# A change to a kernel

A Trainium2 kernel in Tile for eight cores. Each change is traced through the code before it is run; then its result is given, and at the end why.

## The inputs

From the reference program:

~~~python
kernel_name = 'mk_seq_postln_d1_jaxref_r8_03d467'
~~~

The reference program's inputs, by name, type and shape, before any split over the cores:

~~~text
L0_attn_x: bfloat16 [1, 2048, 128]
L0_attn_W_in: bfloat16 [784, 128]
L0_attn_dt_W: bfloat16 [16, 16]
L0_attn_dt_b: bfloat16 [16]
L0_attn_A_log: bfloat16 [16]
L0_attn_D_param: bfloat16 [16]
L0_attn_W_out: bfloat16 [128, 128]
L0_attn_norm_w: bfloat16 [128]
L0_ffn_keys: bfloat16 [16, 128]
L0_ffn_w1: bfloat16 [16, 512, 128]
L0_ffn_b1: bfloat16 [16, 512]
L0_ffn_w2: bfloat16 [16, 128, 512]
L0_ffn_b2: bfloat16 [16, 128]
L0_ffn_rw: bfloat16 [16, 128]
L0_ffn_rb: bfloat16 [16]
~~~

## The kernel

This version passes the check below.

~~~python
import math
import numpy as np
import ml_dtypes
from concourse import mybir
import concourse.bass as bass
BF = mybir.dt.bfloat16
F32 = mybir.dt.float32
ACTF = mybir.ActivationFunctionType
ALU = mybir.AluOpType
AX = mybir.AxisListType
SH = ("core_a", "core_b", "hbm")
def input_shard_spec():
    return {
        "L0_attn_x": (None, SH, None),
        "L0_ffn_w1": (SH, None, None),
        "L0_ffn_w2": (SH, None, None),
        "L0_ffn_b1": (SH, None),
    }
def _consts():
    k = np.arange(128)[:, None]
    t = np.arange(128)[None, :]
    same = (k // 64) == (t // 64)
    i64 = np.arange(64)[None, :]
    ident = (k == t).astype(np.float32)
    tst = (same & (k > t)).astype(np.float32)
    tst128 = (k > t).astype(np.float32)
    ublk = (same & (k <= t)).astype(np.float32)
    cent = ident - 1.0 / 128
    mneg = np.where(i64 < (k % 64), -30000.0, 0.0).astype(np.float32)
    tri = ((k % 64) <= i64).astype(np.float32)
    bd = ((k // 16) == (i64 // 8)).astype(np.float32)
    lo = (k[:, 0] < 64).astype(np.float32)
    on, ze = np.ones(128, np.float32), np.zeros(128, np.float32)
    ind = np.stack([lo, on, on, on, ze, ze, ze, lo, on, lo], 1)
    pres = ident.copy()
    pres[:, 127] = -1.0
    pres[127, :] = 0.0
    cb = np.concatenate([tst, tst128, ublk, cent, mneg, tri, bd, ind, pres], 1).astype(ml_dtypes.bfloat16)
    nh = np.full((128, 2), -0.5, np.float32)
    cf = np.concatenate([ident, nh], 1).astype(np.float32)
    return cb, cf
def kernel(tc, ins, outs):
    nc = tc.nc
    V, S, P, T = nc.vector, nc.scalar, nc.gpsimd, nc.tensor
    x_d, win_d, dtw_d = ins["L0_attn_x"], ins["L0_attn_W_in"], ins["L0_attn_dt_W"]
    cb_np, cf_np = _consts()
    cb_d = nc.inline_tensor(cb_np, name="cbk")
    cf_d = nc.inline_tensor(cf_np, name="cfk")
    G = [list(range(8))]
    pid = V.partition_id()
    C128 = 1.0 / math.sqrt(128.0)
    with tc.sbuf_pool(name="sb", bufs=1) as sb, tc.psum_pool(name="ps", bufs=1) as ps, \
            tc.sbuf_pool(name="sh", bufs=12) as shp, tc.manual_schedule():
        def st(shape, dt, name):
            return sb.tile(shape, dt, name=name)
        def bk(k, dt=F32):
            return ps.tile([128, 512 if dt == F32 else 1024], dt, name="b%d" % k, tag="b%d" % k)
        xb = st([128, 2, 128], BF, "xb")
        wn = st([128, 6, 128], BF, "wn")
        wl = st([16, 128], BF, "wl")
        dtw = st([16, 16], BF, "dtw")
        cb = st([128, 842], BF, "cb")
        cf = st([128, 130], F32, "cf")
        wo = st([128, 128], BF, "wo")
        dtb = st([128, 16], BF, "dtb")
        al = st([128, 16], BF, "al")
        dpar = st([128, 16], BF, "dpar")
        nw = st([128, 1], BF, "nw")
        keys = st([16, 128], BF, "keys")
        rw = st([16, 128], BF, "rw")
        rb = st([16, 1], BF, "rb")
        b2 = st([16, 128], BF, "b2")
        w1n = st([128, 2, 512], BF, "w1n")
        w2n = st([128, 2, 512], BF, "w2n")
        b1 = st([128, 2, 4], BF, "b1")
        ident = st([128, 128], BF, "ident")
        ones = st([128, 512], BF, "ones")
        wall = st([128, 2, 8, 1024], BF, "wall")
        wmine = st([128, 2, 1024], BF, "wmine")
        rx = st([128, 9, 18], F32, "rx")
        tx = st([128, 18], F32, "tx")
        gout = st([64, 2, 8, 256], BF, "gout")
        fin = st([128, 256], BF, "fin")
        u1 = st([128, 2, 132], F32, "u1")
        acc = st([128, 2, 132], F32, "acc")
        xpf = st([128, 2, 128], F32, "xpf")
        wTe = st([128, 256], BF, "wTe")
        wTo = st([128, 256], BF, "wTo")
        nc.sync.dma_start(out=xb[:], in_=x_d[0].rearrange("(t p) d -> p t d", p=128))
        nc.sync.dma_start(out=dtw[:], in_=dtw_d[:, :])
        P.dma_start(out=wl[:], in_=win_d[768:784])
        nc.sync.dma_start(out=wn[:, 0:4], in_=win_d[0:512].rearrange("(p t) d -> p t d", t=4))
        V.memset(ones[:], 1.0)
        V.memset(dtb[:], 0.0)
        V.memset(al[:], 0.0)
        V.memset(dpar[:], 0.0)
        P.dma_start(out=dtb[0:1, :], in_=ins["L0_attn_dt_b"][:].unsqueeze(0))
        P.dma_start(out=al[0:1, :], in_=ins["L0_attn_A_log"][:].unsqueeze(0))
        P.memset(ident[:], 0.0)
        P.affine_select(out=ident[:], in_=ident[:], compare_op=ALU.not_equal, fill=1.0, base=0, pattern=[[-1, 128]], channel_multiplier=1)
        P.dma_start(out=dpar[0:1, :], in_=ins["L0_attn_D_param"][:].unsqueeze(0))
        nc.sync.dma_start(out=cb[:], in_=cb_d[:, :])
        nc.sync.dma_start(out=keys[:], in_=ins["L0_ffn_keys"][:, :])
        nc.sync.dma_start(out=rw[:], in_=ins["L0_ffn_rw"][:, :])
        nc.sync.dma_start(out=wn[:, 4:6], in_=win_d[512:768].rearrange("(t p) d -> p t d", p=128))
        nc.sync.dma_start(out=w1n[:], in_=ins["L0_ffn_w1"].rearrange("e (p t) d -> p e (t d)", p=128))
        nc.sync.dma_start(out=b1[:], in_=ins["L0_ffn_b1"].rearrange("e (p t) -> p e t", p=128))
        nc.sync.dma_start(out=w2n[:], in_=ins["L0_ffn_w2"].rearrange("e d f -> d e f"))
        nc.sync.dma_start(out=nw[:], in_=ins["L0_attn_norm_w"][:].unsqueeze(1))
        nc.sync.dma_start(out=wo[:], in_=ins["L0_attn_W_out"][:, :])
        nc.sync.dma_start(out=rb[:], in_=ins["L0_ffn_rb"][:].unsqueeze(1))
        nc.sync.dma_start(out=cf[:], in_=cf_d[:, :])
        nc.sync.dma_start(out=b2[:], in_=ins["L0_ffn_b2"][:, :])
        S.preload_act_table_set("natural_log_exp_and_others")
        tst, tst128, ublk, cent = (cb[:, 128 * j:128 * (j + 1)] for j in range(4))
        mneg, tri, bdm = (cb[:, 512 + 64 * j:512 + 64 * (j + 1)] for j in range(3))
        ind = [cb[:, 704 + 5 * t:709 + 5 * t] for t in range(2)]
        identf, pres = cf[:, 0:128], cb[:, 714:842]
        nhalf = cf[:, 128:130]
        V.memset(wTe[:], 0.0)
        V.memset(wTo[:], 0.0)
        V.memset(rx[:, 0, :], 0.0)
        step = st([128, 17], F32, "step")
        V.memset(step[:, 0:9], 1.0)
        V.memset(step[:, 9:17], 0.0)
        before = st([128, 9], F32, "before")
        after = st([128, 9], F32, "after")
        V.tensor_copy(before[:], step[:, bass.ds(8 - pid, 9)])
        V.tensor_scalar(after[:], before[:], -1.0, 1.0, ALU.mult, ALU.add)
        V.memset(u1[:, :, 128:129], math.sqrt(128e-5))
        V.memset(xpf[:, :, 127:128], 1.0)
        epsr = st([1, 132], F32, "epsr")
        V.memset(epsr[:, 0:128], 1.0)
        V.memset(epsr[:, 128:129], math.sqrt(128e-6))
        def busy(t_, n, w=128):
            for _ in range(n):
                T.matmul(t_[:, 0:w], ones[:, 0:128], ones[:, 0:w], start=True, stop=True)
        scr = bk(6)
        busy(scr, 4, 512)
        xt2 = bk(2, BF)
        T.transpose(xt2[:16, 0:16], dtw[:], ident[:16, :16])
        dtwT = st([16, 16], BF, "dtwT")
        V.tensor_copy(dtwT[:], xt2[:16, 0:16])
        xt = bk(0, BF)
        for t in range(2):
            T.transpose(xt[:, 128 * t:128 * (t + 1)], xb[:, t, :], ident[:])
        xT = st([128, 256], BF, "xT")
        V.tensor_copy(xT[:], xt[:, 0:256])
        dp = bk(3)
        T.matmul(dp[:, 0:16], wl[:], dtwT[:], start=True, stop=True)
        wdt = st([128, 16], BF, "wdt")
        V.tensor_copy(wdt[:], dp[:, 0:16])
        cctx = tc.collective(replica_groups=G, shared_outs=[wall[:], rx[:], gout[:]], sems=8)
        cc = cctx.__enter__()
        dp = bk(7)
        dtp = dp[:, 0:32]
        bc = bk(4)
        sk = dict(skip_group_check=True)
        w0p = bk(5, BF)
        busy(scr, 1)
        def wtr(j):
            T.transpose(w0p[:, 128 * j:128 * (j + 1)], wn[:, j, :], ident[:])
        wtr(0)
        wtr(1)
        T.matmul(dtp, ones[:, 0:128], dtb[:].unsqueeze(1).to_broadcast([128, 2, 16]), start=True, stop=False, **sk)
        for t in range(2):
            T.matmul(dtp[:, 16 * t:16 * t + 16], xT[:, 128 * t:128 * t + 128], wdt[:], start=False, stop=(t == 1), **sk)
        wtr(2)
        wtr(3)
        T.matmul(bc[:, 0:16], ones[:, 0:128], al[:], start=True, stop=True)
        na = st([128, 32], F32, "na")
        S.activation(na[:], dtp, ACTF.Abs)
        posA = st([128, 16], F32, "posA")
        S.activation(posA[:], bc[:, 0:16], ACTF.Exp)
        ee = st([128, 32], F32, "ee")
        S.activation(ee[:], na[:], ACTF.Exp, scale=-1.0)
        ll = st([128, 32], F32, "ll")
        S.activation(ll[:], ee[:], ACTF.Ln, bias=1.0)
        wT = st([128, 512], BF, "wT")
        V.tensor_copy(wT[:].rearrange("d (p t) -> d t p", t=4), w0p[:, 0:512].rearrange("d (t p) -> d t p", t=4))
        busy(scr, 10)
        busy(scr, 1, 16)
        dt = st([128, 32], F32, "dt")
        V.scalar_tensor_tensor(dt[:], dtp, 0.0, ll[:], ALU.max, ALU.add)
        dA = st([128, 2, 16], BF, "dA")
        V.scalar_tensor_tensor(dA[:], dt[:].rearrange("p (t h) -> p t h", t=2), -1.0,
                               posA[:].unsqueeze(1).to_broadcast([128, 2, 16]), ALU.mult, ALU.mult)
        dAf = dA[:].rearrange("p t h -> p (t h)")
        nat = [bk(1), bk(2)]
        bnat = st([128, 2, 256], BF, "bnat")
        o1 = bk(4)
        T.matmul(nat[0][:], xT[:, 0:128], wT[:], start=True, stop=True)
        T.matmul(o1[:, 0:16], tst128, dA[:, 0], start=True, stop=False)
        T.matmul(o1[:, 0:16], ones[:, 0:128], dA[:, 1], start=False, stop=True)
        T.matmul(o1[:, 16:48], tst128, dAf, start=True, stop=True)
        T.matmul(o1[:, 48:80], tst, dAf, start=True, stop=True)
        T.matmul(nat[1][:], xT[:, 128:256], wT[:], start=True, stop=True)
        T.matmul(o1[:, 80:96], ones[:, 0:128], dpar[:], start=True, stop=True)
        dAr = st([128, 2, 16, 16], BF, "dAr")
        for t in range(2):
            P.tensor_copy(dAr[:, t], dA[:, t, :].unsqueeze(2).to_broadcast([128, 16, 16]))
        def rep(t, g):
            return dAr[:, t, 8 * g:8 * g + 8, :].rearrange("p h n -> p (h n)")
        w1p = bk(6, BF)
        for j in range(2):
            T.transpose(w1p[:, 128 * j:128 * (j + 1)], wn[:, 4 + j, :], ident[:])
        cwv = w1p[:, 0:256].rearrange("p (h n) -> p h n", n=16)
        wev = wTe[:].rearrange("p (h n) -> p h n", n=16)
        wov = wTo[:].rearrange("p (h n) -> p h n", n=16)
        dp2 = bk(7)
        for g in range(2):
            for t in range(2):
                T.matmul(dp2[:, 5 * g:5 * g + 5], rep(t, g), ind[t], start=(t == 0), stop=(t == 1))
        clp = bk(3)
        for g in range(2):
            for t in range(2):
                T.matmul(clp[:, 256 * g + 128 * t:256 * g + 128 * t + 128], rep(t, g), ublk, start=True, stop=True)
        de = st([128, 5, 16], F32, "de")
        S.activation(de[:].rearrange("p v h -> p (v h)"), o1[:, 0:80], ACTF.Exp)
        S.copy(bnat[:, 1], nat[1][:, 256:512])
        Db = st([128, 16], F32, "Db")
        S.copy(Db[:], o1[:, 80:96])
        dec = st([128, 2, 5], F32, "dec")
        dpv = dp2[:, 0:10].rearrange("p (g c) -> p g c", g=2)
        S.activation(tx[:, 0:2], dpv[:, :, 3], ACTF.Exp)
        S.activation(dec[:], dpv, ACTF.Exp)
        bp = bk(4)
        for g in range(2):
            T.matmul(bp[:, 256 * g:256 * g + 256], wT[:, 256 + 128 * g:256 + 128 * g + 128], xT[:], start=True, stop=True)
        bt = st([128, 2, 256], BF, "bt")
        S.copy(bt[:].rearrange("p g t -> p (g t)"), bp[:])
        R = st([128, 2, 4, 4, 64], BF, "R")
        def mkR(eng, t, a):
            hd = dA[:, t, :].rearrange("p (g a r) -> p a g r", g=2, a=4)[:, a]
            eng.tensor_tensor(R[:, t, a].rearrange("p (g r) i -> p g r i", g=2), tri.unsqueeze(1).unsqueeze(1).to_broadcast([128, 2, 2, 64]),
                              hd.unsqueeze(3).to_broadcast([128, 2, 2, 64]), ALU.mult)
        mkR(V, 0, 0)
        V.tensor_copy(bnat[:, 0], nat[0][:, 256:512])
        mkR(P, 1, 0)
        w127 = [st([128, 4], BF, f"w127{e}") for e in range(2)]
        w1v = [w1n[:, e].rearrange("p (t d) -> p t d", t=4) for e in range(2)]
        def last_col(e):
            P.tensor_scalar(w127[e][:], w1v[e][:, :, 127], -1.0, None, ALU.mult)
            P.tensor_copy(w1v[e][:, :, 127], b1[:, e])
        last_col(0)
        mkR(P, 1, 1)
        mkR(P, 1, 2)
        sc = st([128, 5, 16], F32, "sc")
        dtv = dt[:].rearrange("p (t h) -> p t h", t=2)
        V.tensor_tensor(sc[:, 0:1], de[:, 0:1], dtv[:, 0:1], ALU.mult)
        V.tensor_tensor(sc[:, 1:5].rearrange("p (s t) h -> p s t h", s=2), de[:, 1:5].rearrange("p (s t) h -> p s t h", s=2),
                        dtv.unsqueeze(1).to_broadcast([128, 2, 2, 16]), ALU.mult)
        wx = [st([128, 128], BF, f"wx{j}") for j in range(5)]
        def mkwx(eng, out, src, scal):
            eng.tensor_tensor(out.rearrange("p (h q) -> p h q", h=16), src.rearrange("p (h q) -> p h q", h=16),
                              scal.unsqueeze(2).to_broadcast([128, 16, 8]), ALU.mult)
        mkwx(V, wx[0][:], nat[0][:, 0:128], sc[:, 0])
        mkwx(V, wx[2][:], nat[1][:, 0:128], sc[:, 2])
        scr = bk(5)
        busy(scr, 4)
        sp = bk(0)
        for g in range(2):
            for i, (t, v) in enumerate([(0, 0), (1, 2)]):
                T.matmul(sp[:, 64 * g:64 * g + 64], bnat[:, t, 128 * g:128 * g + 128], wx[v][:, 64 * g:64 * g + 64], start=(i == 0), stop=(i == 1))
        V.tensor_copy(wev[:, 0::2], cwv[:, 0::2])
        V.tensor_copy(wov[:, 1::2], cwv[:, 1::2])
        wTc = st([128, 256], BF, "wTc")
        tm = st([128, 2, 64], F32, "tm")
        V.tensor_tensor(tm[:], sp[:, 0:128].rearrange("p (g c) -> p g c", g=2), bdm.unsqueeze(1).to_broadcast([128, 2, 64]), ALU.mult)
        V.tensor_reduce(tx[:, 2:18].rearrange("p (g q) -> p g q", g=2), tm[:].rearrange("p g (h q) -> p g q h", h=8), axis=AX.X, op=ALU.add)
        n1 = cc.remote_dma_broadcast_einops(rx[:, 1:9, :], tx[:], remote_sem=cc.sems[1], repeat="R p f -> S p R f")
        cc.wait_inc(cc.sems[1], n1, acquire=[rx[:]])
        sk = dict(skip_group_check=True)
        cm = st([128, 2, 2, 256], BF, "cm")
        xz = st([128, 2, 256], BF, "xz")
        wx0 = st([128, 2, 128], BF, "wx0")
        wTD = st([128, 128], BF, "wTD")
        clo = st([128, 2, 256], BF, "clo")
        cco = st([128, 2, 256], BF, "cco")
        hb = st([128, 4, 2, 64], BF, "hb")
        Sx, Ls, cbs = [], [], {}
        def decay(a, k):
            d = bk(k)
            T.matmul(d[:], ident[:], mneg.unsqueeze(1).to_broadcast([128, 8, 64]), start=True, stop=False)
            for t in range(2):
                T.matmul(d[:, 256 * t:256 * t + 256], tst, R[:, t, a].rearrange("p h i -> p (h i)"), start=False, stop=(t == 1))
            return d
        def decay_exp(a, d):
            L = st([128, 512], BF, f"L{a}")
            S.activation(L[:], d[:], ACTF.Exp)
            Ls.append(L)
        def scores(a, k):
            d = bk(k)
            for t in range(2):
                for c in range(2):
                    for g in range(2):
                        tok = 128 * t + 64 * c
                        T.matmul(d[64 * c:64 * c + 64, 256 * t + 128 * g:256 * t + 128 * g + 128],
                                 bt[32 * a:32 * a + 32, g, tok:tok + 64], cm[32 * a:32 * a + 32, :, g, tok:tok + 64],
                                 start=True, stop=True)
            cbs[a] = d
        def smul(a):
            s_ = st([128, 512], BF, f"S{a}")
            V.tensor_tensor(s_[:], cbs[a][:], Ls[a][:], ALU.mult)
            Sx.append(s_)
        def prep_w1(e, k):
            hw = bk(k)
            for t in range(4):
                T.matmul(hw[:, 128 * t:128 * t + 128], w1v[e][:, t], ident[:], start=True, stop=False, **sk)
                T.matmul(hw[0:127, 128 * t:128 * t + 128], w127[e][:, t:t + 1].to_broadcast([128, 127]), ident[:], start=False, stop=True, **sk)
            return hw
        def prep_w2(e, k):
            hw = bk(k)
            for t in range(4):
                T.matmul(hw[:, 128 * t:128 * t + 128], w2n[:, e, t:512:4], cent, start=True, stop=True)
            return hw
        def prep_out(e, u, hw):
            S.copy(wmine[:, e, 512 * u:512 * u + 512], hw[:])
        def send(e, u):
            f = slice(512 * u, 512 * u + 512)
            sem = cc.sems[2 + 2 * e + u]
            n = cc.remote_dma_broadcast_einops(wall[:, e, :, f], wmine[:, e, f], remote_sem=sem, repeat="R p f -> S p R f")
            cc.wait_inc(sem, n, acquire=[wall[:, e, :, f]])
        cq = [bk(5), bk(7)]
        for q, w_ in enumerate([wTe, wTo]):
            for g in range(2):
                T.matmul(cq[q][:, 256 * g:256 * g + 256], w_[:, 128 * g:128 * g + 128], xT[:], start=True, stop=True)
            S.copy(cm[:, q].rearrange("p g t -> p (g t)"), cq[q][:])
        d0 = decay(0, 6)
        V.tensor_tensor(wTc[:], wTe[:], wTo[:], ALU.add)
        mkR(V, 0, 1)
        mkwx(V, wx[1][:], nat[0][:, 0:128], sc[:, 1])
        mkwx(V, wx[3][:], nat[0][:, 0:128], sc[:, 3])
        mkwx(V, wx[4][:], nat[1][:, 0:128], sc[:, 4])
        mkR(V, 0, 2)
        mkR(P, 1, 3)
        mkR(P, 0, 3)
        sa = st([128, 2, 8, 9], F32, "sa")
        sT = st([128, 16, 9], F32, "sT")
        sH = st([128, 16, 9], F32, "sH")
        am = st([128, 2, 9], F32, "am")
        P.tensor_tensor(am[:], rx[:, :, 0:2].rearrange("p r g -> p g r"), before[:].unsqueeze(1).to_broadcast([128, 2, 9]), ALU.mult)
        P.tensor_tensor(am[:], am[:], after[:].unsqueeze(1).to_broadcast([128, 2, 9]), ALU.add)
        P.tensor_copy(sa[:], am[:].unsqueeze(2).to_broadcast([128, 2, 8, 9]))
        P.tensor_tensor(sT[:], rx[:, :, 2:18].rearrange("p q c -> p c q"), before[:].unsqueeze(1).to_broadcast([128, 16, 9]), ALU.mult)
        zc = st([128, 2, 128], BF, "zc")
        wp = prep_w1(0, 4)
        lp = bk(5)
        for g in range(2):
            gs = slice(64 * g, 64 * g + 64)
            T.matmul(lp[:, 128 + 64 * g:192 + 64 * g], bnat[:, 0, 128 * g:128 * g + 128], wx[1][:, gs], start=True, stop=True)
        for g in range(2):
            gs = slice(64 * g, 64 * g + 64)
            T.matmul(lp[:, 64 * g:64 + 64 * g], bnat[0:64, 0, 128 * g:128 * g + 128], wx[3][0:64, gs], start=True, stop=True)
            T.matmul(lp[:, 256 + 64 * g:320 + 64 * g], bnat[0:64, 1, 128 * g:128 * g + 128], wx[4][0:64, gs], start=True, stop=True)
        cfull = bk(0)
        for g in range(2):
            T.matmul(cfull[:, 256 * g:256 * g + 256], wTc[:, 128 * g:128 * g + 128], xT[:], start=True, stop=True)
        V.tensor_tensor(hb[:, 0:3].rearrange("p c g q -> p (c g) q"), lp[:, 0:384].rearrange("p (k q) -> p k q", q=64),
                        bdm.unsqueeze(1).to_broadcast([128, 6, 64]), ALU.mult)
        prep_out(0, 0, wp)
        send(0, 0)
        el = st([128, 2, 256], BF, "el")
        S.activation(el[:].rearrange("p g t -> p (g t)"), clp[:], ACTF.Exp)
        S.copy(xz[:, 0], nat[0][:, 0:256])
        decay_exp(0, d0)
        S.copy(xz[:, 1], nat[1][:, 0:256])
        mkwx(P, wTD[:], wT[:, 0:128], Db[:])
        for t in range(2):
            mkwx(P, wx0[:, t], xz[:, t, 0:128], dtv[:, t])
        scr = bk(7)
        busy(scr, 8)
        d1 = decay(1, 5)
        decay_exp(1, d1)
        scores(0, 4)
        scores(1, 7)
        V.tensor_tensor(clo[:].rearrange("p g t -> p (g t)"), cfull[:], el[:].rearrange("p g t -> p (g t)"), ALU.mult)
        V.tensor_scalar(zc[:], xz[:, :, 128:256], -80.0, None, ALU.max)
        d2 = decay(2, 1)
        decay_exp(2, d2)
        scores(2, 2)
        d3 = decay(3, 3)
        V.tensor_tensor_scan(sH[:].rearrange("p c q -> p (c q)"), sa[:].rearrange("p g c q -> p (g c q)"), sT[:].rearrange("p c q -> p (c q)"), 0.0, ALU.mult, ALU.add)
        smul(0)
        scores(3, 4)
        decay_exp(3, d3)
        th = st([128, 2, 128], F32, "th")
        S.activation(th[:], zc[:], ACTF.Exp, scale=-1.0)
        S.activation(th[:], th[:], ACTF.Ln, bias=1.0)
        S.activation(th[:], th[:], ACTF.Exp, scale=-1.0)
        wp = prep_w2(0, 0)
        prep_out(0, 1, wp)
        P.tensor_copy(cco[:, :, 0:64], clo[:, :, 0:64])
        for g in range(2):
            P.tensor_tensor(cco[:, g, 64:256].rearrange("p (c i) -> p c i", c=3), clo[:, g, 64:256].rearrange("p (c i) -> p c i", c=3),
                            dec[:, g, 0:3].unsqueeze(2).to_broadcast([128, 3, 64]), ALU.mult)
        hin = st([128, 2, 64], BF, "hin")
        P.tensor_tensor(hin[:].rearrange("p g (h q) -> p g h q", h=8), bdm.rearrange("p (h q) -> p h q", h=8).unsqueeze(1).to_broadcast([128, 2, 8, 8]),
                        sH[:, :, 8].rearrange("p (g q) -> p g q", g=2).unsqueeze(2).to_broadcast([128, 2, 8, 8]), ALU.mult)
        nwf = st([128, 1], F32, "nwf")
        P.tensor_copy(nwf[:], nw[:])
        k2 = st([16, 128], F32, "k2")
        k3 = st([16, 128], F32, "k3")
        P.tensor_tensor(k2[:], keys[:], keys[:], ALU.add)
        P.tensor_tensor(k2[:], k2[:], rw[:], ALU.add)
        smul(1)
        smul(2)
        smul(3)
        for g in range(2):
            V.scalar_tensor_tensor(hb[:, 3, g], hb[:, 1, g], dec[:, g, 4:5], hb[:, 2, g], ALU.mult, ALU.add)
        sz = st([128, 2, 128], F32, "sz")
        P.tensor_tensor(sz[:, 0], th[:, 0], xz[:, 0, 128:256], ALU.mult)
        P.tensor_tensor(sz[:, 1], th[:, 1], xz[:, 1, 128:256], ALU.mult)
        send(0, 1)
        yp = [bk(5), bk(0)]
        def skip(t):
            T.matmul(yp[t][:, 128:129], epsr[:, 0:128], epsr[:, 128:129], start=True, stop=True)
            T.matmul(yp[t][:, 0:128], xT[:, 128 * t:128 * t + 128], wTD[:], start=True, stop=False, **sk)
            for c in range(max(1, 2 * t), 2 * t + 2):
                q = c % 2
                for g in range(2):
                    T.matmul(yp[t][64 * q:64 * q + 64, 64 * g:64 * g + 64], clo[:, g, 64 * c:64 * c + 64], hb[:, [0, 1, 3][c - 1], g, :],
                             start=False, stop=False, **sk)
        def carry(t):
            for g in range(2):
                T.matmul(yp[t][:, 64 * g:64 * g + 64], cco[:, g, 128 * t:128 * t + 128], hin[:, g, :], start=False, stop=False, **sk)
        def intra(t, a):
            for q in range(2):
                for g in range(2):
                    for r in range(2):
                        h = 8 * g + 2 * a + r
                        off = 256 * t + 128 * g + 64 * r
                        T.matmul(yp[t][64 * q:64 * q + 64, 8 * h:8 * h + 8],
                                 Sx[a][64 * q:64 * q + 64, off:off + 64], wx0[64 * q:64 * q + 64, t, 8 * h:8 * h + 8],
                                 start=False, stop=(a == 3 and q == 1 and g == 1 and r == 1), **sk)
        y2 = st([128, 2, 128], BF, "y2")
        yT = st([128, 2, 128], BF, "yT")
        sq = st([128, 2, 132], F32, "sq")
        ms = st([128, 2], F32, "ms")
        rr = st([128, 2], F32, "rr")
        ss = st([128, 2], F32, "ss")
        rs = st([128, 2], F32, "rs")
        xfb = st([128, 256], BF, "xfb")
        xlo = st([128, 256], BF, "xlo")
        kh = st([128, 16], BF, "kh")
        kl = st([128, 16], BF, "kl")
        def ysq(t):
            S.activation(sq[:, t, 0:129], yp[t][:, 0:129], ACTF.Square, scale=C128, accum_out=ms[:, t:t + 1])
            P.tensor_tensor(rr[:, t:t + 1], ms[:, t:t + 1], nhalf[:, 0:1], ALU.pow)
        def ygate(t):
            V.tensor_tensor(y2[:, t], yp[t][:, 0:128], sz[:, t], ALU.mult)
        ao = {}
        xfp = {}
        def ytr(t):
            yt = bk(3 + t, BF)
            T.transpose(yt[:, 0:128], y2[:, t], ident[:])
            V.tensor_copy(yT[:, t], yt[:, 0:128])
            if t == 0:
                V.tensor_scalar(b2m[:], b2m[:], 1.0 / 128, None, ALU.mult)
                V.tensor_scalar(b2c[:], b2[:], b2m[:], None, ALU.subtract)
                V.tensor_scalar(k3[:], k2[:], k2[:, 127:128], None, ALU.subtract)
                V.tensor_tensor(k3[:, 127:128], rb[:], nk[:], ALU.subtract)
        def proj(t):
            ao[t] = bk(2 - t)
            T.matmul(ao[t][:, 0:128], yT[:, t], woT[:], start=True, stop=True)
        def ln1(t):
            ln1u(t)
            ln1s(t)
        def ln1u(t):
            V.scalar_tensor_tensor(u1[:, t, 0:128], ao[t][:, 0:128], rr[:, t:t + 1], xc[:, t], ALU.mult, ALU.add)
        def ln1s(t):
            V.scalar_tensor_tensor(sq[:, t, 0:129], u1[:, t, 0:129], 1.0 / 128, u1[:, t, 0:129], ALU.mult, ALU.mult, accum_out=ss[:, t:t + 1])
            P.tensor_tensor(rs[:, t:t + 1], ss[:, t:t + 1], nhalf[:, 0:1], ALU.pow)
        def ln1n(t):
            V.tensor_scalar(xpf[:, t, 0:127], u1[:, t, 0:127], rs[:, t:t + 1], None, ALU.mult)
        def ln1x(t):
            xfp[t] = bk([3, 7][t])
            T.transpose(xfp[t][:, 0:128], xpf[:, t], identf)
        scr = bk(7)
        busy(scr, 7)
        skip(0)
        intra(0, 0)
        intra(0, 1)
        carry(0)
        intra(0, 2)
        intra(0, 3)
        wxp = bk(6)
        T.matmul(wxp[:, 0:128], wo[:], cent, start=True, stop=True)
        for t in range(2):
            T.matmul(wxp[:, 128 + 128 * t:256 + 128 * t], xT[:, 128 * t:128 * t + 128], cent, start=True, stop=True)
        busy(scr, 5)
        ksq = st([16, 128], F32, "ksq")
        nk = st([16, 1], F32, "nk")
        S.activation(ksq[:], keys[:], ACTF.Square, accum_out=nk[:])
        b2m = st([16, 1], F32, "b2m")
        b2c = st([16, 128], BF, "b2c")
        V.tensor_reduce(b2m[:], b2[:], axis=AX.X, op=ALU.add)
        ygate(0)
        ysq(0)
        woT = st([128, 128], BF, "woT")
        V.tensor_scalar(woT[:], wxp[:, 0:128], nwf[:], None, ALU.mult)
        xc = st([128, 2, 128], F32, "xc")
        S.copy(xc[:].rearrange("p t d -> p (t d)"), wxp[:, 128:384])
        S.preload_act_table_set("gelu_and_others")
        ytr(0)
        skip(1)
        busy(scr, 2)
        proj(0)
        for a in range(4):
            intra(1, a)
            if a == 1:
                T.transpose(scr[:, 384:400], k3[:], identf[:16, :16])
                carry(1)
        last_col(1)
        wp = prep_w1(1, 6)
        wp2 = prep_w2(1, 5)
        busy(scr, 7)
        ln1(0)
        V.tensor_copy(kh[:], scr[:, 384:400])
        V.tensor_tensor(kl[:], scr[:, 384:400], kh[:], ALU.subtract)
        ln1n(0)
        ln1x(0)
        ysq(1)
        ygate(1)
        prep_out(1, 0, wp)
        send(1, 0)
        prep_out(1, 1, wp2)
        V.tensor_copy(xfb[:, 0:128], xfp[0][:, 0:128])
        V.tensor_tensor(xlo[:, 0:128], xfp[0][:, 0:128], xfb[:, 0:128], ALU.subtract)
        ytr(1)
        units = [(h, r, j) for h in range(2) for j in range(2) for r in range(8)]
        NU = len(units)
        DONE0 = 23
        hid = {}
        def mm1p(i):
            s, r, j = units[i]
            hp = bk([2, 6, 4][i % 3] if i < 28 else [7, 6, 4, 2][i - 28])
            for t in range(4):
                T.matmul(hp[:, 128 * t:128 * t + 128], wall[:, s, r, 128 * t:128 * t + 128], xfb[:, 128 * j:128 * j + 128], start=True, stop=True)
            hid[i] = (shp.tile([128, 512], BF, name="hs"), hp)
        def mm1a(i):
            if i < NU - 1:
                S.activation(hid[i][0][:], hid[i][1][:], ACTF.Gelu)
            else:
                for u in range(2):
                    S.activation(hid[i][0][:, 256 * u:256 * u + 256], hid[i][1][:, 256 * u:256 * u + 256], ACTF.Gelu)
        def mm1(i):
            mm1p(i)
            mm1a(i)
        gate = st([128, 2, 16], F32, "gate")
        ops = {}
        def mm2p(i):
            s, r, j = units[i]
            op, f = bk([0, 5, 3, 1][i % 4]), 0
            for t in range(4):
                T.matmul(op[:, f:f + 128], hid[i][0][:, 128 * t:128 * t + 128], wall[:, s, r, 512 + 128 * t:512 + 128 * t + 128], start=(t == 0), stop=(t == 3))
            ops[i] = (op, f)
        def mm2v(i):
            s, r, j = units[i]
            e = 2 * r + s
            op, f = ops[i]
            if i in (0, 8):
                V.tensor_scalar(acc[:, j, 0:128], op[:, f:f + 128], gate[:, j, e:e + 1], None, ALU.mult)
            else:
                V.scalar_tensor_tensor(acc[:, j, 0:128], op[:, f:f + 128], gate[:, j, e:e + 1], acc[:, j, 0:128], ALU.mult, ALU.add)
        def mm2(i):
            mm2p(i)
            mm2v(i)
        lg = {}
        m8 = st([128, 2, 8], F32, "m8")
        lz = st([128, 2, 16], F32, "lz")
        tg = st([128, 2, 16], F32, "tg")
        mk = st([128, 2, 16], F32, "mk")
        den = st([128, 2, 16], F32, "den")
        num = st([128, 2, 16], F32, "num")
        rec = st([128, 2, 16], F32, "rec")
        gb = st([128, 2, 16], BF, "gb")
        gsum = st([128, 2], F32, "gsum")
        def logits(j):
            lg[j] = bk(7)
            xs = slice(128 * j, 128 * j + 128)
            T.matmul(lg[j][:, 0:16], xfb[:, xs], kh[:], start=True, stop=False)
            T.matmul(lg[j][:, 0:16], xfb[:, xs], kl[:], start=False, stop=False)
            T.matmul(lg[j][:, 0:16], xlo[:, xs], kh[:], start=False, stop=True)
        def route_a(j):
            lz_src = lg[j][:, 0:16]
            V.max(m8[:, j], lz_src)
            V.tensor_tensor(lz[:, j], lz_src, m8[:, j, 0:1].to_broadcast([128, 16]), ALU.subtract)
            V.tensor_tensor(mk[:, j], lz_src, m8[:, j, 3:4].to_broadcast([128, 16]), ALU.is_ge)
        def route_t(j):
            S.activation(tg[:, j], lz[:, j], ACTF.Tanh, scale=0.5)
        def route_b(j):
            V.tensor_scalar(den[:, j], tg[:, j], -1.0, 1.0, ALU.mult, ALU.add)
            V.scalar_tensor_tensor(num[:, j], tg[:, j], 1.0, mk[:, j], ALU.add, ALU.mult)
            V.reciprocal(rec[:, j], den[:, j])
            V.tensor_tensor(gate[:, j], num[:, j], rec[:, j], ALU.mult)
        gT = st([16, 256], BF, "gT")
        mm1p(0)
        mm1p(1)
        proj(1)
        logits(0)
        mm1a(0)
        ln1u(1)
        send(1, 1)
        mm1a(1)
        route_a(0)
        route_t(0)
        ln1s(1)
        mm1(2)
        route_b(0)
        ln1n(1)
        s2 = st([128, 2], F32, "s2")
        rs2 = st([128, 2], F32, "rs2")
        def ln_square(j):
            V.scalar_tensor_tensor(sq[:, j, 0:129], acc[:, j, 0:129], 1.0 / 128, acc[:, j, 0:129], ALU.mult, ALU.mult, accum_out=s2[:, j:j + 1])
            P.tensor_tensor(rs2[:, j:j + 1], s2[:, j:j + 1], nhalf[:, 0:1], ALU.pow)
        def ln_out(j):
            V.tensor_scalar(fin[:, 128 * j:128 * j + 128], acc[:, j, 0:128], rs2[:, j:j + 1], None, ALU.mult)
            n = cc.remote_dma_broadcast_einops(gout[:, j], fin[:, 128 * j:128 * j + 128], remote_sem=cc.sems[6 + j], repeat="R (p k) f -> S p R (k f)", sizes={"k": 2})
            cc.wait_inc(cc.sems[6 + j], n, acquire=[gout[:, j]])
            nc.sync.dma_start(out=outs[0][0].rearrange("(r t p k) d -> p t r (k d)", r=8, t=2, k=2)[:, j], in_=gout[:, j])
        for i in range(NU):
            mm2p(i)
            if i == 3:
                ln1x(1)
                V.tensor_copy(xfb[:, 128:256], xfp[1][:, 0:128])
            if i == 8:
                route_b(1)
            mm2v(i)
            if i == 0:
                mm1(3)
            if i == 3:
                V.tensor_tensor(xlo[:, 128:256], xfp[1][:, 0:128], xfb[:, 128:256], ALU.subtract)
            if i == 6:
                logits(1)
                V.max(m8[:, 1], lg[1][:, 0:16])
            if i == 7:
                V.tensor_tensor(lz[:, 1], lg[1][:, 0:16], m8[:, 1, 0:1].to_broadcast([128, 16]), ALU.subtract)
                V.tensor_tensor(mk[:, 1], lg[1][:, 0:16], m8[:, 1, 3:4].to_broadcast([128, 16]), ALU.is_ge)
            if i == 8:
                V.tensor_copy(gb[:], gate[:])
                V.tensor_reduce(gsum[:], gate[:], axis=AX.X, op=ALU.add)
            if i == 9:
                V.tensor_scalar(acc[:, :, 128], gsum[:], math.sqrt(128e-5), None, ALU.mult)
            if i == 12:
                gtp = bk(7, BF)
                for j in range(2):
                    T.transpose(gtp[:16, 128 * j:128 * j + 128], gb[:, j, :], ident[:])
                V.tensor_copy(gT[:], gtp[:16, 0:256])
            if i == 16:
                r_ps = bk(7)
                for j in range(2):
                    T.matmul(r_ps[:, 128 * j:128 * j + 128], xfb[:, 128 * j:128 * j + 128], pres, start=True, stop=False)
                    T.matmul(r_ps[:, 128 * j:128 * j + 128], xlo[:, 128 * j:128 * j + 128], pres, start=False, stop=True)
                    T.matmul(r_ps[:, 256 + 128 * j:384 + 128 * j], gT[:, 128 * j:128 * j + 128], b2c[:], start=True, stop=True)
            if i in (17, 19):
                j = (i - 17) // 2
                V.tensor_tensor(acc[:, j, 0:128], r_ps[:, 256 + 128 * j:384 + 128 * j], acc[:, j, 0:128], ALU.add)
            if i in (18, 20):
                j = (i - 18) // 2
                V.scalar_tensor_tensor(acc[:, j, 0:128], r_ps[:, 128 * j:128 * j + 128], gsum[:, j:j + 1], acc[:, j, 0:128], ALU.mult, ALU.add)
            if 0 < i <= 24:
                mm1(i + 3)
            if 24 <= i < NU - 4:
                mm1(i + 4)
            if i == 7:
                route_t(1)
            if i == DONE0:
                ln_square(0)
            if i == DONE0 + 2:
                ln_out(0)
        ln_square(1)
        ln_out(1)
        cctx.__exit__(None, None, None)
~~~

## The check

Each version is built for the chip and then run in the instruction-level simulator with its race detector on. The run must end, and the outputs must be finite and agree with the reference within bounds. A version can fail by a data race, a semaphore race, a deadlock, NaN or inf, wrong values, a read of memory that it has not written, or a refusal by the build. The simulator fills memory that was never written with NaN and refuses most reads of bytes that still belong to an earlier tile. Tile gives a tile its slot at its first write; tiles of one tag take their slots in the order in which the code first writes them, while other ready work may be reordered; a deadlock over slots is found when the kernel is built. The race detector takes semaphore waits and drains, with what follows from them, as order. Queue order serves between TensorE's matmuls and transposes, except in the row-tile case below; on another engine it does not order a compute instruction's write after an earlier compute instruction's read, whatever the distance. It also counts as data races, when nothing orders them, two engines on one PSUM bank and 32-partition quadrant, reads included; two matmuls from different row tiles of one tiling mode into one bank and quadrant; and two Pool instructions in which different Q7 cores both read or both write the same 16 partitions, the cores being counted from each operand's start partition. A wait on an engine's compute instruction covers its earlier compute instructions. Most reads of SBUF or PSUM bytes last written under another tensor's name are refused, padding included.

## Change 1, to the kernel above

~~~diff
--- before.py
+++ after.py
@@ -129,9 +129,6 @@
         V.tensor_scalar(after[:], before[:], -1.0, 1.0, ALU.mult, ALU.add)
         V.memset(u1[:, :, 128:129], math.sqrt(128e-5))
         V.memset(xpf[:, :, 127:128], 1.0)
-        epsr = st([1, 132], F32, "epsr")
-        V.memset(epsr[:, 0:128], 1.0)
-        V.memset(epsr[:, 128:129], math.sqrt(128e-6))
         def busy(t_, n, w=128):
             for _ in range(n):
                 T.matmul(t_[:, 0:w], ones[:, 0:128], ones[:, 0:w], start=True, stop=True)
@@ -388,6 +385,9 @@
         S.activation(th[:], zc[:], ACTF.Exp, scale=-1.0)
         S.activation(th[:], th[:], ACTF.Ln, bias=1.0)
         S.activation(th[:], th[:], ACTF.Exp, scale=-1.0)
+        ksq = st([16, 128], F32, "ksq")
+        nk = st([16, 1], F32, "nk")
+        S.activation(ksq[:], keys[:], ACTF.Square, accum_out=nk[:])
         wp = prep_w2(0, 0)
         prep_out(0, 1, wp)
         P.tensor_copy(cco[:, :, 0:64], clo[:, :, 0:64])
@@ -414,7 +414,6 @@
         send(0, 1)
         yp = [bk(5), bk(0)]
         def skip(t):
-            T.matmul(yp[t][:, 128:129], epsr[:, 0:128], epsr[:, 128:129], start=True, stop=True)
             T.matmul(yp[t][:, 0:128], xT[:, 128 * t:128 * t + 128], wTD[:], start=True, stop=False, **sk)
             for c in range(max(1, 2 * t), 2 * t + 2):
                 q = c % 2
@@ -445,8 +444,8 @@
         kh = st([128, 16], BF, "kh")
         kl = st([128, 16], BF, "kl")
         def ysq(t):
-            S.activation(sq[:, t, 0:129], yp[t][:, 0:129], ACTF.Square, scale=C128, accum_out=ms[:, t:t + 1])
-            P.tensor_tensor(rr[:, t:t + 1], ms[:, t:t + 1], nhalf[:, 0:1], ALU.pow)
+            S.activation(sq[:, t, 0:128], yp[t][:, 0:128], ACTF.Square, scale=C128, accum_out=ms[:, t:t + 1])
+            P.tensor_scalar(rr[:, t:t + 1], ms[:, t:t + 1], 1e-6, -0.5, ALU.add, ALU.pow)
         def ygate(t):
             V.tensor_tensor(y2[:, t], yp[t][:, 0:128], sz[:, t], ALU.mult)
         ao = {}
@@ -457,9 +456,8 @@
             V.tensor_copy(yT[:, t], yt[:, 0:128])
             if t == 0:
                 V.tensor_scalar(b2m[:], b2m[:], 1.0 / 128, None, ALU.mult)
+                V.tensor_tensor(kl[:], wxp[:, 384:400], kh[:], ALU.subtract)
                 V.tensor_scalar(b2c[:], b2[:], b2m[:], None, ALU.subtract)
-                V.tensor_scalar(k3[:], k2[:], k2[:, 127:128], None, ALU.subtract)
-                V.tensor_tensor(k3[:, 127:128], rb[:], nk[:], ALU.subtract)
         def proj(t):
             ao[t] = bk(2 - t)
             T.matmul(ao[t][:, 0:128], yT[:, t], woT[:], start=True, stop=True)
@@ -477,7 +475,7 @@
             xfp[t] = bk([3, 7][t])
             T.transpose(xfp[t][:, 0:128], xpf[:, t], identf)
         scr = bk(7)
-        busy(scr, 7)
+        busy(scr, 4)
         skip(0)
         intra(0, 0)
         intra(0, 1)
@@ -489,9 +487,10 @@
         for t in range(2):
             T.matmul(wxp[:, 128 + 128 * t:256 + 128 * t], xT[:, 128 * t:128 * t + 128], cent, start=True, stop=True)
         busy(scr, 5)
-        ksq = st([16, 128], F32, "ksq")
-        nk = st([16, 1], F32, "nk")
-        S.activation(ksq[:], keys[:], ACTF.Square, accum_out=nk[:])
+        V.tensor_scalar(k3[:], k2[:], k2[:, 127:128], None, ALU.subtract)
+        V.tensor_tensor(k3[:, 127:128], rb[:], nk[:], ALU.subtract)
+        T.transpose(wxp[:, 384:400], k3[:], identf[:16, :16])
+        busy(scr, 5)
         b2m = st([16, 1], F32, "b2m")
         b2c = st([16, 128], BF, "b2c")
         V.tensor_reduce(b2m[:], b2[:], axis=AX.X, op=ALU.add)
@@ -501,6 +500,7 @@
         V.tensor_scalar(woT[:], wxp[:, 0:128], nwf[:], None, ALU.mult)
         xc = st([128, 2, 128], F32, "xc")
         S.copy(xc[:].rearrange("p t d -> p (t d)"), wxp[:, 128:384])
+        S.copy(kh[:], wxp[:, 384:400])
         S.preload_act_table_set("gelu_and_others")
         ytr(0)
         skip(1)
@@ -509,15 +509,12 @@
         for a in range(4):
             intra(1, a)
             if a == 1:
-                T.transpose(scr[:, 384:400], k3[:], identf[:16, :16])
                 carry(1)
         last_col(1)
         wp = prep_w1(1, 6)
         wp2 = prep_w2(1, 5)
         busy(scr, 7)
         ln1(0)
-        V.tensor_copy(kh[:], scr[:, 384:400])
-        V.tensor_tensor(kl[:], scr[:, 384:400], kh[:], ALU.subtract)
         ln1n(0)
         ln1x(0)
         ysq(1)
~~~

### Trace

1. The hunks in order.
 - Setup: the SBUF tile `epsr` [1,132] and its two memsets go.
 - After the third `th` activation: `ksq`, `nk` and the ScalarE Square with `accum_out=nk[:]` arrive.
 - `skip(t)`: the fp32 matmul into `yp[t][:, 128:129]` (banks 5 and 0) goes.
 - `ysq(t)`: Square covers columns 0:128 instead of 0:129; the Pool `pow` becomes `P.tensor_scalar(..., 1e-6, -0.5, ALU.add, ALU.pow)`.
 - `ytr(0)`: the two `k3` writes go; `kl` from `wxp[:, 384:400]` arrives.
 - `busy(scr, 7)` becomes 4.
 - After `wxp` is filled: the `k3` writes, a transpose into `wxp[:, 384:400]` (bank 6) and `busy(scr, 5)`.
 - After `xc`: `S.copy(kh[:], wxp[:, 384:400])`.
 - The transpose into `scr` (bank 7) and the VectorE `kh`/`kl` lines go.

2. Does any reader of `epsr` remain? Its only uses were the definition, the memsets and the `skip` matmul, and all are removed. No wait on another engine depended on those memsets. Closed.

3. Does `nk` have its inputs? `keys` is a whole [16,128] DMA near the start, and the full `ksq` and `nk` are written by the activation. On ScalarE its neighbours are `th` Exp before and `prep_out(0, 1, wp)` after; it needs nothing later. Square ran in the same table phase before, ahead of `S.preload_act_table_set("gelu_and_others")`, and `ysq(0)` also uses it there. The names are bound before `V.tensor_tensor(k3[:, 127:128], rb[:], nk[:], ...)`.

4. Without the `epsr` matmul, what opens the accumulation in `yp[t]`? The next line is `T.matmul(yp[t][:, 0:128], xT[...], wTD[:], start=True, stop=False, **sk)`, with M=128 and N=128. The Trainium skill's PSUM page says such a matmul clears the bits of the whole 2 KiB bank on the quadrants it writes, here all four, and overwrites its outputs.
 For t=0, c=1 adds into partitions 64:128; `carry` and `intra` add columns within 0:128. For t=1, c=2 and 3 add both halves. No other `start=True` enters that bank until its next tile. The removed matmul's own start preceded this one, so nothing relied on it.

5. Is column 128 of `yp` or `sq` now read unwritten? `ygate` reads `yp[t][:, 0:128]`, and `ysq` now reads 0:128. `sq[:, t, 128]` is an output of `ln1s` and `ln_square`, never an input. Those two read `u1[:, t, 0:129]` and `acc[:, j, 0:129]`, whose column 128 comes from its own memset and from the `i == 9` line. Closed.

6. Is the norm the same value? Before, the added term was (sqrt(128e-6)·C128)² = 128e-6/128 = 1e-6, within the accumulated sum. Now `ms` is the mean of squares, and Pool computes (ms + 1e-6)^-0.5. The positional form (out, in, scalar1, scalar2, op0, op1) matches `V.tensor_scalar(after[:], before[:], -1.0, 1.0, ALU.mult, ALU.add)`. Operands are [128,1] fp32 in SBUF, so the rule that Pool cannot touch PSUM is kept. `ALU.pow` already runs on Pool with exponent -0.5 in tensor form; the Trainium skill does not say whether the immediate form takes it, which leaves a small doubt. `ln1u` reads `rr[:, t:t + 1]`, written for t=0 and t=1 before each use. All Pool operands begin at partition 0, so each core keeps its own partitions.

7. Is `k3` complete when transposed? `k2` is formed on Pool by two adds after `k3 = st(...)`. VectorE then writes all 128 columns of `k3`, rewrites column 127 from `rb` and `nk`, and TensorE transposes `k3[:]`. Tile tracks these cross-engine dependencies. The column-127 write has the same order as before, and nothing reads `k3` between.
 Could the queues wait in a circle? VectorE waits on Pool's `k2` and ScalarE's `nk`; both precede any instruction that needs this transpose. TensorE has already issued `intra(0, 3)` and the `wxp` matmuls. VectorE's preceding work, through `smul(3)` and `hb[:, 3, g]`, needs only earlier banks. No cycle.

8. Does the transpose spoil bank 6? `wxp` is an fp32 tile of 512 columns: 0:128 for `woT`, 128:384 for `xc`, and 384:400 new. 400 is within 512. The three matmuls into it have `start=True, stop=True`, so no group is open. The PSUM page says a start clears bits and not data, so the earlier results survive. The transpose of [16,128] fp32 by `identf[:16, :16]` gives [128,16] fp32, the same shapes and dtypes as the removed one into `scr`. K=16 sits in the first row group while the earlier matmuls are K=128 full tiles: is that a row-tile conflict? The check counts different row tiles of one tiling mode; the full-array matmuls are not of the small tile's mode, and between the transpose and the next write to the bank, `prep_w1(1, 6)`, the readers intervene.

9. Bank 6 readers: VectorE `woT`, ScalarE `xc`, ScalarE `kh`, VectorE `kl`. Can two engines read the bank together? `wxp` is one tile, and Tile's bank tracking serializes any same-bank pair of engines within a tensor. `kl` also needs `kh`, so it follows ScalarE's last read. No collision.

10. Is `wxp` still live at `kl`, and is the name bound? `ytr` is a closure; `wxp = bk(6)` executes before `ytr(0)`. The next tile of tag b6 is `wp = prep_w1(1, 6)`, first written after `ytr(0)`, `skip(1)`, `proj(0)` and `intra(1, 3)`. Its slot waits for the release, which covers the VectorE `kl` read. VectorE reaches `kl` after `yT[:, 0]` without needing `prep_w1(1, 6)`, so this wait closes. `ytr(1)` skips the block because t is 1.

11. Are `kh` and `kl` correct and ready? `S.copy(kh[:])` rounds fp32 to bf16; `kl` is the fp32 source minus that `kh`, so the split is self-consistent. `kl` has one PSUM input, within VectorE's limit of one. `logits(0)` reads both much later. The copy of `kh` stands before the gelu preload.

12. What of bank 7? `scr` now receives only `busy` matmuls, on columns 0:128, and has no reader, as the earlier `scr` in bank 5. Its next holder is `logits(0)`, also written by TensorE. The removed VectorE read takes its wait with it, and nobody else needed it. The counts 4, 5 and 5 alter timing only.

13. `b2m`, `b2c`: `b2m` is reduced before `ytr(0)` and scaled there; inserting `kl` between the scaling and `b2c` breaks no dependency.

14. Weighing: no fault was found. The riskiest new access is the VectorE read of `wxp[:, 384:400]` in `ytr(0)`, in a bank ScalarE also reads. It is closed by its dependence on `kh` from `S.copy(kh[:], wxp[:, 384:400])` and by `prep_w1(1, 6)` coming later. The remaining doubt is the build's acceptance of Pool's immediate `add`, `pow`. The forecast is that the version passes.

Verdict before the run: it passes the check (chance of passing: 88 in 100).

### Result

The version was refused by the build.

~~~text
AssertionError: tensor_scalar on nc.gpsimd: op0=add and op1=pow must each be one of bypass, add, subtract, mult, max, min, is_equal, is_gt, is_ge, is_le, is_lt, the Pool engine's TENSOR_SCALAR op set (neuron-cc: NCC_IXCG966 "Instruction engine check failed (Pool)"; a bit-vector op pair is a Vector-engine-only form there, NCC_IBIR766). not_equal and the bit-vector ops run on nc.vector.tensor_scalar; divide, pow, mod and abs_max on neither engine's tensor_scalar
~~~

## Trying a fix

The message refuses a `tensor_scalar` on `nc.gpsimd` with op0=add and op1=pow: Pool's set for that instruction holds `add` but not `pow`. The only such call is the line in `ysq(t)` that the change put in place of a Pool `tensor_tensor` with `ALU.pow`; step 6 left this form as a doubt. The message bars `pow` from VectorE's `tensor_scalar` too, so moving the line there cures nothing. A repair has to add 1e-6 to `ms` and raise the sum to -0.5 through an accepted form. Pool can add with a single-op `tensor_scalar`, as `last_col` multiplies, and then use `tensor_tensor` with `nhalf`, as `ln1s` and `ln_square` do. This keeps `epsr` and its matmul removed. No other printed `tensor_scalar` uses `pow`.

~~~diff
--- before.py
+++ after.py
@@ -446,5 +446,6 @@
         def ysq(t):
             S.activation(sq[:, t, 0:128], yp[t][:, 0:128], ACTF.Square, scale=C128, accum_out=ms[:, t:t + 1])
-            P.tensor_scalar(rr[:, t:t + 1], ms[:, t:t + 1], 1e-6, -0.5, ALU.add, ALU.pow)
+            P.tensor_scalar(rr[:, t:t + 1], ms[:, t:t + 1], 1e-6, None, ALU.add)
+            P.tensor_tensor(rr[:, t:t + 1], rr[:, t:t + 1], nhalf[:, 0:1], ALU.pow)
         def ygate(t):
             V.tensor_tensor(y2[:, t], yp[t][:, 0:128], sz[:, t], ALU.mult)
~~~

Both instructions use forms the kernel already builds on Pool, and their result is (ms + 1e-6)^-0.5. The second works in place on `rr`, from partition 0 in every operand, so each core reads its own partitions, and Tile orders the pair. No tile is added. The refusal came at build, so the remaining risk is a hidden fault in the moved transpose or the bank 6 reads by ScalarE and VectorE; their order appears sound. Chance of passing: 90 in 100.

The patched version passed the check.

The run confirms that the build accepts the two-instruction form and that the moved `k3`, `kh` and `kl` lines pass with it; no hunk was tested alone, and the patched version was not run on a chip. The patch cures the fault. It keeps the removal of `epsr` and gives up only the fused form, for one more Pool instruction per `ysq`. The add could also stand on VectorE.

## Why change 1 failed

The deciding rule is that an instruction's ops are checked against the set of that instruction on that engine. It comes from the build's message. Shapes, dtypes and memory play no part.

Before the change, `pow` stood on Pool only in `tensor_tensor`, with the exponent read from `nhalf`, for `rr`, `rs` and `rs2` alike. For `rr` the epsilon came through the extra PSUM column summed by `accum_out`, so no fused add was needed.

On a chip. The build refuses this version, so no program exists and nothing reaches a chip.

The trace in hindsight. Step 6 reached the right line and passed it. It said "`ALU.pow` already runs on Pool with exponent -0.5 in tensor form" and left the immediate form as "a small doubt"; acceptance of an op was carried from one instruction to another without support. The argument order was taken from a VectorE line with `mult` and `add`, which says nothing about `pow` on Pool. The printed code gave a hint: every `pow` in the passing kernel is a `P.tensor_tensor` against `nhalf`, a two-column constant of -0.5 shipped from `cf_np`, and the epsilon was carried in an extra column of the squared operand, filled by a matmul, a memset or the `i == 9` line. No `tensor_scalar` there uses `pow`. That pattern justified a lower chance, though not a certain refusal.

Step 14 named the read of `wxp[:, 384:400]` as the riskiest access and forecast a pass; the doubt that it listed last was the fault.

Step 8's dismissal of a row-tile conflict follows the check's words, "different row tiles of one tiling mode", and the kernel before the change already mixed full-array `busy` matmuls with this transpose in one bank, in `scr`. The patched version keeps the transpose into `wxp[:, 384:400]` and passes.

To carry over. When a change moves an ALU op to another instruction or another engine, check the op against the set of that instruction on that engine: `pow` is outside the set of `tensor_scalar` on Pool and on VectorE alike, and a constant operand tensor such as `nhalf` in passing code can be a sign of that.
